# A change to a kernel

A Trainium2 kernel in raw Bass. Each change is traced through the code before it is run; then its result is given, and at the end why.

## The inputs

From the reference program:

~~~python
kernel_name = 'mk_gnn_resnorm_d1_gnn_r32_07c37c'
_drawn_inputs = setup_inputs
def setup_inputs(seed: int=0):
    np.random.seed(seed)
    _w = jnp.asarray
    def _rec_inputs():
        import jax
        import jax.numpy as jnp
        _gk = jax.random.key(seed)
        x = -0.000202 + 1 * jax.random.normal(jax.random.fold_in(_gk, 1), (50000, 128), jnp.float32)
        src = jax.random.randint(jax.random.fold_in(_gk, 2), (25000,), 0, 50000, jnp.int32)
        dst = jnp.minimum((50000 * jax.random.uniform(jax.random.fold_in(_gk, 3), (25000,)) ** 2.0).astype(jnp.int32), 49999)
        _o = jnp.argsort(dst, stable=True)
        src = src[_o]
        dst = dst[_o]
        return (x, src, dst)
    x, src, dst = _rec_inputs()
    def _L0_gnn_setup():
        import jax, jax.numpy as jnp
        import numpy as np
        N, E, D, H = (50000, 25000, 128, 4)
        DH = D // H
        BN_EPS = 1e-05
        key = jax.random.key(seed)
        ks = jax.random.split(key, 16)
        s = 0.02
        inp = {'x': jax.random.normal(ks[0], (N, D), dtype=jnp.float32), 'edge_index': jax.random.randint(ks[1], (2, E), 0, N, dtype=jnp.int64), 'Wk': jax.random.normal(ks[2], (D, D), dtype=jnp.float32) * s, 'bk': jnp.zeros((D,), jnp.float32), 'Wm': jax.random.normal(ks[3], (D, D), dtype=jnp.float32) * s, 'bm': jnp.zeros((D,), jnp.float32), 'Wq': jax.random.normal(ks[4], (D, D), dtype=jnp.float32) * s, 'bq': jnp.zeros((D,), jnp.float32), 'W1': jax.random.normal(ks[5], (D, D), dtype=jnp.float32) * s, 'b1': jnp.zeros((D,), jnp.float32), 'gamma': jnp.ones((D,), jnp.float32), 'beta': jnp.zeros((D,), jnp.float32), 'W2': jax.random.normal(ks[6], (D, D), dtype=jnp.float32) * s, 'b2': jnp.zeros((D,), jnp.float32)}
        return inp
    _L0_gnn_all = _L0_gnn_setup()
    _L0_gnn_in = {k: v for k, v in _L0_gnn_all.items() if k in ('Wk', 'bk', 'Wm', 'bm', 'Wq', 'bq', 'W1', 'b1', 'gamma', 'beta', 'W2', 'b2')}
    del _L0_gnn_all
    return {'x': x, 'src': src, 'dst': dst, 'L0_gnn_Wk': _L0_gnn_in['Wk'], 'L0_gnn_bk': _L0_gnn_in['bk'], 'L0_gnn_Wm': _L0_gnn_in['Wm'], 'L0_gnn_bm': _L0_gnn_in['bm'], 'L0_gnn_Wq': _L0_gnn_in['Wq'], 'L0_gnn_bq': _L0_gnn_in['bq'], 'L0_gnn_W1': _L0_gnn_in['W1'], 'L0_gnn_b1': _L0_gnn_in['b1'], 'L0_gnn_gamma': _L0_gnn_in['gamma'], 'L0_gnn_beta': _L0_gnn_in['beta'], 'L0_gnn_W2': _L0_gnn_in['W2'], 'L0_gnn_b2': _L0_gnn_in['b2']}
def setup_inputs(seed=0):
    import zlib
    import numpy as np
    out = dict(_drawn_inputs(seed))
    spreads = {'L0_gnn_bk': (0.0, 0.8),
     'L0_gnn_bm': (0.0, 0.1),
     'L0_gnn_bq': (0.0, 0.8),
     'L0_gnn_b1': (0.0, 0.8),
     'L0_gnn_gamma': (1.0, 0.547),
     'L0_gnn_beta': (0.0, 0.503),
     'L0_gnn_b2': (0.0, 0.1)}
    factors = {'L0_gnn_Wk': 8.0, 'L0_gnn_Wq': 8.0}
    for name, (base, spread) in spreads.items():
        noise = np.random.default_rng([zlib.crc32(name.encode()), seed]).standard_normal(out[name].shape)
        drawn = base * np.exp(spread * noise) if base else spread * noise
        out[name] = jnp.asarray(drawn.astype(out[name].dtype))
    for name, factor in factors.items():
        out[name] = (out[name] * factor).astype(out[name].dtype)
    return out
~~~

## The kernel

This version passes the check below. Parts that the changes do not touch are left out, as marked.

~~~python
import math
from contextlib import ExitStack
import concourse.bass as bass
from concourse import mybir
F32 = mybir.dt.float32
BF16 = mybir.dt.bfloat16
I32 = mybir.dt.int32
U16 = mybir.dt.uint16
ALU = mybir.AluOpType
ACT = mybir.ActivationFunctionType
AX = mybir.AxisListType
N = 50000
E = 25000
D = 128
H = 4
DH = D // H
EPS = 1e-5
P = 128
TILES = -(-E // P)
U = 7
GROUPS = TILES // U
PAIRS = GROUPS // 2
GW = U * P
ROWS = TILES * P
SORT = 256
SR = TILES // 2
LP = E // SORT
NPP = 390
CN = 13
CHUNKS = NPP // CN
RINGD = 6
CW = CN * D
TAIL = N - P * NPP
LOW = -1.0e30
SKIP = 100000
HALF = N // 2
def build(nc, x, src, dst, Wk, bk, Wm, bm, Wq, bq, W1, b1, gamma, beta, W2, b2, y, DEBUG=None):
    ctx = ExitStack()
    with ctx:
        def sb(name, shape, dt=F32):
            return ctx.enter_context(nc.sbuf_tensor(name, shape, dt))
        def sem(name):
            return ctx.enter_context(nc.semaphore(name))
        xdst_d = nc.dram_tensor("xdst_d", [GROUPS, P, GW], F32).ap()
        scores_d = nc.dram_tensor("scores_d", [ROWS, H], F32).ap()
        alpha_d = nc.dram_tensor("alpha_d", [ROWS, H], F32).ap()
        same_d = nc.dram_tensor("same_d", [P * SORT], BF16).ap()
# ... lines 48 to 51 left out
        wk, wq, wm, w1, w2 = (sb(n, [P, D]) for n in ("wk", "wq", "wm", "w1", "w2"))
# ... lines 53 to 60 left out
        big = sb("big", [P, ROWS])
# ... lines 62 to 66 left out
        rows = sb("rows", [P, 2, GW])
        ringA = sb("ringA", [P, 2, GW])
        ringB = sb("ringB", [P, 2, GW])
        flags = sb("flags", [P, 2, GW + 2], BF16)
        small = sb("small", [P, 2, U * H])
        sc = sb("sc", [P, TILES * H])
        gs = sb("gs", [P, H, TILES])
# ... lines 74 to 76 left out
        lnst = sb("lnst", [P, RINGD, CN * 6])
        lnsm = sb("lnsm", [P, RINGD, 8, CN])
        room = sb("room", [P, RINGD * CW])
        used = [0]
        def take(n):
            used[0] += n
            assert used[0] <= RINGD * CW
            return room[:, used[0] - n:used[0]]
# ... lines 85 to 99 left out
        xin = [room[:, i * CW:(i + 1) * CW] for i in range(RINGD)]
        PS = [ctx.enter_context(nc.psum_tensor(f"ps{i}", [P, 1024], F32)) for i in range(4)]
        pace = {n: sem(f"pace_{n}") for n in ("sp", "pool", "act", "dve", "pe")}
# ... lines 103 to 107 left out
        dve_step, act_step, pe_step, pool_step = sem("dve_step"), sem("act_step"), sem("pe_step"), sem("pool_step")
# ... lines 109 to 136 left out
        weights_ready = sem("weights_ready")
        a_out = [sem(f"a_out{h}") for h in range(2)]
        alpha_in = sem("alpha_in")
        f_in = [sem(f"f_in{h}") for h in range(2)]
        o_made = sem("o_made")
        o_turned = sem("o_turned")
        run_sums = sem("run_sums")
        h_made = sem("h_made")
        h_kept = sem("h_kept")
# ... lines 146 to 152 left out
        d_in = [sem(f"d_in{i}") for i in range(RINGD)]
        d_out = [sem(f"d_out{i}") for i in range(RINGD)]
        d_added, d_var, d_sd, d_scale, d_done = (sem(f"d_{n}") for n in ("added", "var", "sd", "scale", "done"))
        tail_in, tail_out = sem("tail_in"), sem("tail_out")
        e_in = [sem(f"e_in{h}") for h in range(2)]
        e_relu, e_made, e_read, e_var, e_sd, e_scale, e_done = (
            sem(f"e_{n}") for n in ("relu", "made", "read", "var", "sd", "scale", "done"))
        e_out = [sem(f"e_out{h}") for h in range(2)]
        def hold(eng, name, s, value):
            if isinstance(value, int):
                if value > 0:
                    eng.wait_ge(s, value)
            else:
                eng.wait_ge(s, value)
                eng.sem_inc(pace[name], 1)
        class Steps:
            def __init__(self, eng, name, s):
                self.eng, self.name, self.sem, self.n, self.local = eng, name, s, 0, 0
            def __call__(self, ins):
                ins.then_inc(self.sem, 1)
                self.local += 1
            def skip(self, n):
                self.eng.sem_inc(self.sem, n)
                self.local += n
            def settle(self):
                hold(self.eng, self.name, self.sem, self.n + self.local)
            def loop(self, eng, first, last, body):
                self.n, self.local = self.n + self.local, 0
                start = self.n
                body(first)
                self.settle()
                once = self.local
                self.local = 0
                with eng.Fori(first + 1, last) as i:
                    self.n = start + once + (i - (first + 1)) * once
                    body(i)
                    self.settle()
                    assert self.local == once, (self.local, once)
                self.n, self.local = start + (last - first) * once, 0
        def group(t, g):
            return t[:, bass.ds(g * GW, GW)]
        block = ctx.enter_context(nc.Block())
        @block.sync
        def _(sp):
# ... lines 197 to 210 left out
            def save(i):
                for h in range(2):
                    hold(sp, "sp", kd_in[h], (i + 1) * 16 * U)
                    sp.dma_start(xdst_d[bass.ds(2 * i + h, 1), :, :].rearrange("o p n -> (o p) n"),
                                 rows[:, h, :]).then_inc(kd_saved[h], 16)
            save(0)
            with sp.Fori(1, PAIRS) as i:
                save(i)
            sp.wait_ge(s_kept, GROUPS)
            sp.dma_start(scores_d.rearrange("(p t) h -> p (t h)", p=P), sc[:, :]).then_inc(scores_out, 16)
            for h in range(2):
                sp.wait_ge(a_out[h], 16 * U * PAIRS)
            sp.dma_start(sc[:, :], alpha_d.rearrange("(p t) h -> p (t h)", p=P)).then_inc(alpha_in, 16)
            sp.wait_ge(marks_out, 16)
            def load_marks(i):
                for h in range(2):
                    g = 2 * i + h
                    hold(sp, "sp", h_kept, g - 1)
                    sp.dma_start(flags[:, h, 0:GW + 1],
                                 same_d[bass.ds(g * GW, GW + 1)].partition_broadcast(P)).then_inc(f_in[h], 16)
            load_marks(0)
            with sp.Fori(1, PAIRS) as i:
                load_marks(i)
            xv = x[0:P * NPP, :].rearrange("(p n) d -> p (n d)", p=P)
            sp.wait_ge(weights_ready, 2)
            def dense(i):
                for k in range(RINGD):
                    hold(sp, "sp", d_out[k], i * 16)
                    sp.dma_start(xin[k], xv[:, bass.ds((RINGD * i + k) * CW, CW)]).then_inc(d_in[k], 16)
            dense(0)
            with sp.Fori(1, CHUNKS // RINGD) as i:
                dense(i)
            sp.wait_ge(d_out[0], 16 * (CHUNKS // RINGD))
            sp.dma_start(xin[0][0:TAIL, 0:D], x[P * NPP:N, :]).then_inc(tail_in, 16)
            def load_rows(i):
                for h in range(2):
                    g = 2 * i + h
                    hold(sp, "sp", e_done, g - 1)
                    sp.dma_start(ringB[:, h, :],
                                 xdst_d[bass.ds(g, 1), :, :].rearrange("o p n -> (o p) n")).then_inc(e_in[h], 16)
            for h in range(2):
                sp.wait_ge(kd_saved[h], 16 * PAIRS)
            load_rows(0)
            with sp.Fori(1, PAIRS) as i:
                load_rows(i)
            for k in range(RINGD):
                sp.wait_ge(d_out[k], 16 * (CHUNKS // RINGD))
            sp.wait_ge(tail_out, 16)
            for h in range(2):
                sp.wait_ge(e_out[h], 16 * U * PAIRS)
        @block.gpsimd
        def _(pool):
# ... lines 263 to 294 left out
            def ahead(index, i, h, extra=None):
                g = 2 * i + h
                step(pool.tensor_copy(stage[:, h, :], index[:, bass.ds(g * U, U)]))
                if extra is not None:
                    step(pool.tensor_copy(small[:, h, :], extra[:, bass.ds(g * U * H, U * H)]))
                step.settle()
            def gather(i, h, table, index, out, width, done):
                ahead(index, i, h)
                for k in range(U):
                    pool.indirect_dma_start(
                        out=out[:, h, k * width:(k + 1) * width], out_offset=None, in_=table,
                        in_offset=bass.IndirectOffsetOnAxis(ap=stage[:, h, k:k + 1], axis=0)).then_inc(done[h], 16)
            pool.wait_ge(indexed, 1)
            def keys(i):
                for h in range(2):
                    hold(pool, "pool", kd_turned, 2 * i + h - 1)
                    hold(pool, "pool", kd_saved[h], i * 16)
                    gather(i, h, x[:, :], dst_i, rows, D, kd_in)
            step.loop(pool, 0, PAIRS, keys)
            pool.wait_ge(kd_turned, GROUPS)
            for h in range(2):
                pool.wait_ge(kd_saved[h], 16 * PAIRS)
            def scores(i):
                for h in range(2):
                    hold(pool, "pool", qs_turned, 2 * i + h - 1)
                    gather(i, h, x[:, :], src_i, rows, D, qs_in)
# ... lines 321 to 324 left out
            def by_src(i):
                for h in range(2):
                    hold(pool, "pool", g_kept, 2 * i + h - 1)
                    gather(i, h, scores_d[:, :], row_i, small, H, g_in)
# ... lines 329 to 331 left out
            def to_dst(i):
                for h in range(2):
                    hold(pool, "pool", a_out[h], i * 16 * U)
                    ahead(row_i, i, h, gsf)
                    for k in range(U):
                        pool.indirect_dma_start(
                            out=alpha_d[:, :], out_offset=bass.IndirectOffsetOnAxis(ap=stage[:, h, k:k + 1], axis=0),
                            in_=small[:, h, k * H:(k + 1) * H], in_offset=None).then_inc(a_out[h], 16)
# ... lines 340 to 343 left out
            def weigh(i):
                for h in range(2):
                    g = 2 * i + h
                    hold(pool, "pool", o_turned, g - 1)
                    pool.tensor_tensor(ringA[:, h, :].rearrange("p (n d) -> p n d", d=DH),
                                       group(big, g).rearrange("p (n d) -> p n d", d=DH),
                                       sc[:, bass.ds(g * U * H, U * H)].unsqueeze(2).to_broadcast([P, U * H, DH]),
                                       ALU.mult).then_inc(o_made, 1)
# ... lines 352 to 355 left out
            def add(i):
                for k in range(RINGD):
                    hold(pool, "pool", d_in[k], (i + 1) * 16)
                    v = xin[k].rearrange("p (n d) -> p n d", d=D)
                    pool.tensor_tensor(v, v, rest[:, :].unsqueeze(1).to_broadcast([P, CN, D]),
                                       ALU.add).then_inc(d_added, 1)
# ... lines 362 to 364 left out
            pool.wait_ge(tail_in, 16)
            pool.tensor_tensor(xin[0][0:TAIL, 0:D], xin[0][0:TAIL, 0:D], rest[0:TAIL, :], ALU.add).then_inc(d_added, 1)
            for k in range(RINGD):
                pool.wait_ge(d_out[k], 16 * (CHUNKS // RINGD))
            pool.wait_ge(tail_out, 16)
            def finals(i):
                for h in range(2):
                    hold(pool, "pool", e_out[h], i * 16 * U)
                    ahead(out_i, i, h)
                    hold(pool, "pool", e_done, 2 * i + h + 1)
                    for k in range(U):
                        pool.indirect_dma_start(
                            out=y[:, :], out_offset=bass.IndirectOffsetOnAxis(ap=stage[:, h, k:k + 1], axis=0),
                            in_=rows[:, h, k * D:(k + 1) * D], in_offset=None,
                            bounds_check=N - 1, oob_is_err=False).then_inc(e_out[h], 16)
            step.loop(pool, 0, PAIRS, finals)
        @block.scalar
        def _(act):
            step = Steps(act, "act", act_step)
            act.wait_ge(biases_in, 16 * 7)
            def keys(i):
                for h in range(2):
                    g = 2 * i + h
                    hold(act, "act", kd_turned, g + 1)
                    hold(act, "act", k_made, g - 1)
                    act.activation(ringA[:, h, :], PS[0][:, 0:GW], ACT.Identity).then_inc(kx_ready, 1)
                    hold(act, "act", k_made, g + 1)
                    act.activation(group(big, g), PS[1][:, 0:GW], ACT.Identity, bias=bkc[:, 0:1]).then_inc(k_kept, 1)
            keys(0)
            with act.Fori(1, PAIRS) as i:
                keys(i)
            act.wait_ge(k_made, GROUPS)
            def scores(i):
                for h in range(2):
                    g = 2 * i + h
                    hold(act, "act", qs_turned, g + 1)
                    hold(act, "act", m_made, g - 1)
                    act.activation(ringA[:, h, :], PS[0][:, 0:GW], ACT.Identity).then_inc(qx_ready, 1)
            scores(0)
            with act.Fori(1, PAIRS) as i:
# ... lines 405 to 407 left out
            def square(i):
                for h in range(2):
                    g = 2 * i + h
                    hold(act, "act", h_kept, g + 1)
                    step.settle()
                    step(act.activation(rows[:, h, :], group(big, g), ACT.Square,
                                        accum_out=sums[:, 1, bass.ds(g, 1)]))
                    act.sem_inc(pace["act"], 1)
# ... lines 416 to 421 left out
            act.activation(bn[:, 8:9], bn[:, 7:8], ACT.Relu).then_inc(bn_rest, 1)
            def normalise(n, k, p, data, out, done):
                for j in range(n):
                    ins = act.activation(out[0:p, j * D:(j + 1) * D], data[0:p, j * D:(j + 1) * D], ACT.Identity,
                                         bias=lnsm[0:p, k, 6, j:j + 1], scale=lnsm[0:p, k, 5, j:j + 1])
                ins.then_inc(done, 1)
            def root(n, k, p, sd):
                act.activation(lnsm[0:p, k, 4, 0:n], lnsm[0:p, k, 3, 0:n], ACT.Sqrt, scale=1.0 / D,
                               bias=epsc[0:p, 0:1]).then_inc(sd, 1)
            yv = y[0:P * NPP, :].rearrange("(p n) d -> p (n d)", p=P)
            def store(c, k):
                hold(act, "act", d_scale, c + 1)
                normalise(CN, k, P, xin[k], xin[k], d_done)
                hold(act, "act", d_done, c + 1)
                act.dma_start(yv[:, bass.ds(c * CW, CW)], xin[k]).then_inc(d_out[k], 16)
            def dense(i):
                for k in range(RINGD):
                    c = RINGD * i + k
                    hold(act, "act", d_var, c + 1)
                    root(CN, k, P, d_sd)
                    if not isinstance(c, int) or c > 0:
                        store(c - 1, (k - 1) % RINGD)
            dense(0)
            with act.Fori(1, CHUNKS // RINGD) as i:
                dense(i)
            store(CHUNKS - 1, RINGD - 1)
            act.wait_ge(d_var, CHUNKS + 1)
            root(1, 0, TAIL, d_sd)
            act.wait_ge(d_scale, CHUNKS + 1)
            normalise(1, 0, TAIL, xin[0], xin[0], d_done)
            act.wait_ge(d_done, CHUNKS + 1)
            act.dma_start(y[P * NPP:N, :], xin[0][0:TAIL, 0:D]).then_inc(tail_out, 16)
            def relu(g, h):
                hold(act, "act", e_made, g - 1)
                act.activation(ringA[:, h, :], group(big, g), ACT.Relu, bias=bn[:, 7:8],
                               scale=bn[:, 5:6]).then_inc(e_relu, 1)
            def edge_root(g, h):
                hold(act, "act", e_var, g + 1)
                root(U, h, P, e_sd)
            def final(g, h, scattered):
                hold(act, "act", e_scale, g + 1)
                hold(act, "act", e_out[h], scattered * 16 * U)
                normalise(U, h, P, ringB[:, h, :], rows[:, h, :], e_done)
            relu(0, 0)
            relu(1, 1)
            edge_root(0, 0)
            with act.Fori(1, PAIRS) as i:
                for h in range(2):
                    g = 2 * i + h
                    relu(g, h)
                    edge_root(g - 1, 1 - h)
                    final(g - 2, h, i - 1)
            edge_root(GROUPS - 1, 1)
            final(GROUPS - 2, 0, PAIRS - 1)
            final(GROUPS - 1, 1, PAIRS - 1)
        @block.vector
        def _(dve):
            step = Steps(dve, "dve", dve_step)
            def two(view, w):
                return view.rearrange("p (n two s) -> p n two s", two=2, s=w)
            def exchange(a, b, w):
                ia, ib = two(a, w), two(b, w)
                step.settle()
                step(dve.tensor_tensor(ib[:, :, 0, :], ia[:, :, 0, :], ia[:, :, 1, :], ALU.min))
                step(dve.tensor_tensor(ib[:, :, 1, :], ia[:, :, 0, :], ia[:, :, 1, :], ALU.max))
                return b, a
            def mirror(a, b, w):
                ia, ib = two(a, w), two(b, w)
                step.settle()
                step(dve.tensor_tensor(ib[:, :, 0, :], ia[:, :, 0, :], ia[:, :, 1, ::-1], ALU.min))
                step(dve.tensor_tensor(ib[:, :, 1, :], ia[:, :, 0, ::-1], ia[:, :, 1, :], ALU.max))
                return b, a
            def sign(a, b, col):
                step.settle()
                step(dve.tensor_scalar(b, a, signs[:, col:col + 1], None, ALU.mult))
                return b, a
# ... lines 498 to 538 left out
            def high(values, tmp1, tmp2, out):
                step.settle()
                step(dve.tensor_scalar(tmp1, values, float(HALF), None, ALU.is_ge))
                step(dve.tensor_scalar(tmp2, values, 2.0, -float(2 * HALF + 32767), ALU.mult, ALU.add))
                step.settle()
                step(dve.tensor_tensor(tmp1, tmp1, tmp2, ALU.mult))
                step.settle()
                step(dve.tensor_scalar(tmp2, values, -1.0, float(HALF + 32895), ALU.mult, ALU.add))
                step.settle()
                step(dve.tensor_tensor(out, tmp1, tmp2, ALU.add))
# ... lines 549 to 561 left out
            def mark(same, n):
                dve.sem_inc(sorted_keys, 1)
                step(dve.tensor_tensor(same[:, 1:SORT], key1[:, 1:SORT], key1[:, 0:SORT - 1], ALU.is_equal))
                dve.wait_ge(shifted, 2 * n + 1)
                step(dve.tensor_tensor(same[:, 0:1], key1[:, 0:1], PS[0][:, 0:1], ALU.is_equal))
                step.settle()
                dve.sem_inc(marks, 1)
                dve.wait_ge(shifted, 2 * n + 2)
                rows_ = P if n == 0 else SR
                step(dve.tensor_copy(same[0:rows_, SORT:SORT + 1], PS[0][0:rows_, 2:3]))
                step.settle()
# ... lines 573 to 657 left out
            def take_scores(i):
                for h in range(2):
                    g = 2 * i + h
                    hold(dve, "dve", g_in[h], (i + 1) * 16 * U)
                    dve.tensor_copy(gs[:, :, bass.ds(g * U, U)],
                                    small[:, h, :].rearrange("p (t h) -> p h t", h=H)).then_inc(g_kept, 1)
# ... lines 664 to 667 left out
            K = H + 1
# ... lines 669 to 704 left out
            def forward(count, data, mask, start, op0, op1, whole):
                step.settle()
                for j in range(count):
                    step(dve.tensor_tensor_scan(fwds[j], mask, data[j], start, op0, op1))
                cross(count, False, lambda j: fwds[j][:, SORT - 1:SORT], whole, start, op0, op1)
                for j in range(count):
                    step(dve.tensor_tensor_scan(fwds[j], mask, data[j], carry[0:SR, j:j + 1], op0, op1))
                step.settle()
            def backward(count, whole):
                for j in range(count):
                    step(dve.scalar_tensor_tensor(fwds[j], sn_, 0.0, fwds[j], ALU.is_equal, ALU.mult))
                step.settle()
                for j in range(count):
                    step(dve.tensor_tensor_scan(bwds[j][:, ::-1], sn_[:, ::-1], fwds[j][:, ::-1], 0.0,
                                                ALU.mult, ALU.add))
                cross(count, True, lambda j: bwds[j][:, 0:1], whole, 0.0, ALU.mult, ALU.add)
                for j in range(count):
                    step(dve.tensor_tensor_scan(bwds[j][:, ::-1], sn_[:, ::-1], fwds[j][:, ::-1],
                                                carry[0:SR, j:j + 1], ALU.mult, ALU.add))
                step.settle()
# ... lines 725 to 752 left out
            def scan(g, h, i):
                hold(dve, "dve", o_turned, g + 1)
                hold(dve, "dve", f_in[h], i * 16)
                hold(dve, "dve", h_made, g - 1)
                hold(dve, "dve", run_sums, g)
                first = isinstance(g, int) and g == 0
                dve.tensor_tensor_scan(ringB[:, h, :], flags[:, h, 0:GW], PS[0][:, 0:GW],
                                       0.0 if first else ringB[:, 1 - h, GW - 1:GW],
                                       ALU.mult, ALU.add).then_inc(run_sums, 1)
            def keep(g, h):
                hold(dve, "dve", h_made, g + 1)
                dve.scalar_tensor_tensor(group(big, g), flags[:, h, 1:GW + 1], 0.0, PS[1][:, 0:GW],
                                         ALU.is_equal, ALU.mult,
                                         accum_out=sums[:, 0, bass.ds(g, 1)]).then_inc(h_kept, 1)
            scan(0, 0, 1)
            with dve.Fori(1, PAIRS) as i:
                for h in range(2):
                    g = 2 * i + h
                    keep(g - 2, h)
                    scan(g - 1, 1 - h, i + h)
            scan(GROUPS - 1, 1, PAIRS)
            keep(GROUPS - 2, 0)
            keep(GROUPS - 1, 1)
            dve.wait_ge(squares, 1)
            dve.wait_ge(h_kept, GROUPS)
            step(dve.tensor_reduce(bn[:, 0:2], sums[:, :, :], AX.X, ALU.add))
            step.settle()
# ... lines 780 to 798 left out
            step.settle()
            dve.sem_inc(rest_ready, 1)
            def moments(n, k, p, data, var):
                s = lnst[0:p, k, 0:6 * n].rearrange("p (n s) -> p n s", s=6)
                q = lnsm[0:p, k]
                for j in range(n):
                    step(dve.bn_stats(lnst[0:p, k, 6 * j:6 * j + 6], data[0:p, j * D:(j + 1) * D]))
                step.settle()
                step(dve.tensor_tensor(q[:, 0, 0:n], s[:, :, 1], s[:, :, 4], ALU.add))
                step(dve.tensor_tensor(q[:, 1, 0:n], s[:, :, 1], s[:, :, 4], ALU.subtract))
                step(dve.tensor_tensor(q[:, 2, 0:n], s[:, :, 2], s[:, :, 5], ALU.add))
                step.settle()
                step(dve.tensor_tensor(q[:, 1, 0:n], q[:, 1, 0:n], q[:, 1, 0:n], ALU.mult))
                step.settle()
                dve.scalar_tensor_tensor(q[:, 3, 0:n], q[:, 1, 0:n], D / 4.0, q[:, 2, 0:n],
                                         ALU.mult, ALU.add).then_inc(var, 1)
            def factors(n, k, p, ready):
                q = lnsm[0:p, k]
                step(dve.reciprocal(q[:, 5, 0:n], q[:, 4, 0:n]))
                step.settle()
                dve.scalar_tensor_tensor(q[:, 6, 0:n], q[:, 0, 0:n], -0.5, q[:, 5, 0:n],
                                         ALU.mult, ALU.mult).then_inc(ready, 1)
            def dense(i):
                for k in range(RINGD):
                    c = RINGD * i + k
                    hold(dve, "dve", d_added, c + 1)
                    hold(dve, "dve", d_done, c - RINGD + 1)
                    moments(CN, k, P, xin[k], d_var)
                    if isinstance(c, int) and c == 0:
                        step.skip(1)
                    else:
                        hold(dve, "dve", d_sd, c)
                        factors(CN, (k - 1) % RINGD, P, d_scale)
            step.loop(dve, 0, CHUNKS // RINGD, dense)
            dve.wait_ge(d_sd, CHUNKS)
            factors(CN, RINGD - 1, P, d_scale)
            dve.wait_ge(d_added, CHUNKS + 1)
            dve.wait_ge(d_done, CHUNKS)
            moments(1, 0, TAIL, xin[0], d_var)
            dve.wait_ge(d_sd, CHUNKS + 1)
            factors(1, 0, TAIL, d_scale)
            dve.wait_ge(d_done, CHUNKS + 1)
            def edges(i):
                for h in range(2):
                    g = 2 * i + h
                    if isinstance(g, int) and g == 0:
                        step.skip(1)
                    else:
                        hold(dve, "dve", e_sd, g)
                        factors(U, 1 - h, P, e_scale)
                    hold(dve, "dve", e_in[h], (i + 1) * 16)
                    z = ringB[:, h, :]
                    zv = z.rearrange("p (n d) -> p n d", d=D)
                    step(dve.tensor_tensor(zv, zv, b2r[:, :].unsqueeze(1).to_broadcast([P, U, D]), ALU.add))
                    step.settle()
                    hold(dve, "dve", e_made, g + 1)
                    dve.tensor_tensor(z, z, PS[h][:, 0:GW], ALU.add).then_inc(e_read, 1)
                    hold(dve, "dve", e_read, g + 1)
                    hold(dve, "dve", e_done, g - 1)
                    moments(U, h, P, z, e_var)
            step.loop(dve, 0, PAIRS, edges)
            dve.wait_ge(e_sd, GROUPS)
            factors(U, 1, P, e_scale)
        @block.tensor
        def _(pe):
            pe.wait_ge(consts, 1)
            def wide(out, w, data):
                pe.matmul(out[:, 0:512], w[:, :], data[:, 0:512], start=True, stop=True)
                return pe.matmul(out[:, 512:GW], w[:, :], data[:, 512:GW], start=True, stop=True)
            def flip(out, data):
                for k in range(U):
                    last = pe.transpose(out[:, k * P:(k + 1) * P], data[:, k * P:(k + 1) * P], ident[:, :])
                return last
            def after_sort(n):
                pe.wait_ge(sorted_keys, n + 1)
                if n:
                    pe.wait_ge(kx_ready, GROUPS)
                    pe.wait_ge(k_kept, GROUPS)
                pe.matmul(PS[0][:, 0:1], down[:, :], key1[:, SORT - 1:SORT], start=True, stop=True).then_inc(shifted, 1)
                pe.wait_ge(marks, 2 * n + 1)
# ... lines 879 to 892 left out
            def keys(i):
                for h in range(2):
                    g = 2 * i + h
                    hold(pe, "pe", kd_in[h], (i + 1) * 16 * U)
                    hold(pe, "pe", kx_ready, g)
                    flip(PS[0], rows[:, h, :]).then_inc(kd_turned, 1)
                    hold(pe, "pe", kx_ready, g + 1)
                    hold(pe, "pe", k_kept, g)
                    wide(PS[1], wk, ringA[:, h, :]).then_inc(k_made, 1)
            keys(0)
            with pe.Fori(1, PAIRS) as i:
# ... lines 904 to 906 left out
            def scores(i):
                for h in range(2):
                    g = 2 * i + h
                    hold(pe, "pe", qs_in[h], (i + 1) * 16 * U)
                    hold(pe, "pe", qx_ready, g)
                    flip(PS[0], rows[:, h, :]).then_inc(qs_turned, 1)
                    hold(pe, "pe", qx_ready, g + 1)
                    hold(pe, "pe", qk_ready, g)
                    wide(PS[1], wq, ringA[:, h, :]).then_inc(q_made, 1)
                    hold(pe, "pe", m_kept, g)
                    for k in range(U):
# ... lines 918 to 927 left out
            with pe.Fori(1, PAIRS) as i:
                scores(i)
            pe.wait_ge(g_kept, GROUPS)
            for h in range(H):
                for c in range(2):
# ... lines 933 to 953 left out
            pe.wait_ge(weights_ready, 1)
            def flip_sums(g, h):
                hold(pe, "pe", o_made, g + 1)
                hold(pe, "pe", run_sums, g)
                flip(PS[0], ringA[:, h, :]).then_inc(o_turned, 1)
            def first_layer(g, h):
                hold(pe, "pe", run_sums, g + 1)
                hold(pe, "pe", h_kept, g)
                wide(PS[1], w1, ringB[:, h, :]).then_inc(h_made, 1)
            flip_sums(0, 0)
            flip_sums(1, 1)
            first_layer(0, 0)
# ... lines 966 to 972 left out
            pe.matmul(PS[2][:, 0:D], bn[:, 8:9].to_broadcast([P, P]), w2[:, :], start=True, stop=True)\
              .then_inc(rest_made, 1)
            def edges(i):
                for h in range(2):
                    g = 2 * i + h
                    hold(pe, "pe", e_relu, g + 1)
                    hold(pe, "pe", e_read, g - 1)
                    for k in range(U):
                        last = pe.matmul(PS[h][:, k * D:(k + 1) * D], ringA[:, h, k * P:(k + 1) * P], w2[:, :],
                                         start=True, stop=True)
                    last.then_inc(e_made, 1)
# ... lines 984 to 986 left out
_NAMES = ["x", "src", "dst", "L0_gnn_Wk", "L0_gnn_bk", "L0_gnn_Wm", "L0_gnn_bm", "L0_gnn_Wq", "L0_gnn_bq",
          "L0_gnn_W1", "L0_gnn_b1", "L0_gnn_gamma", "L0_gnn_beta", "L0_gnn_W2", "L0_gnn_b2"]
def kernel(**inputs):
# ... lines 990 to 994 left out
    for name in _NAMES:
        a = np.ascontiguousarray(inputs[name])
        arrays[f"in_{name}"] = a
        args.append(nc.dram_tensor(f"in_{name}", a.shape, mybir.dt.from_np(a.dtype), kind="ExternalInput").ap())
    y = nc.dram_tensor("y", (N, D), F32, kind="ExternalOutput").ap()
# ... lines 1000 to 1002 left out
~~~

## The check

Each version is built for the chip and then run in the instruction-level simulator with its race detector on. The run must end, and the outputs must be finite and agree with the reference within bounds. A version can fail by a data race, a semaphore race, a deadlock, NaN or inf, wrong values, a read of memory that it has not written, or a refusal by the build. The simulator fills memory that was never written with NaN and refuses most reads of bytes that still belong to an earlier tile.

## Change 1, to the kernel above

~~~diff
--- before.py
+++ after.py
@@ -20,6 +20,7 @@
 U = 7
 GROUPS = TILES // U
 PAIRS = GROUPS // 2
+QUADS = GROUPS // 4
 GW = U * P
 ROWS = TILES * P
 SORT = 256
@@ -30,6 +31,7 @@
 CHUNKS = NPP // CN
 RINGD = 6
 CW = CN * D
+CA = 9
 TAIL = N - P * NPP
 LOW = -1.0e30
 SKIP = 100000
@@ -67,7 +69,7 @@
         rows = sb("rows", [P, 2, GW])
         ringA = sb("ringA", [P, 2, GW])
         ringB = sb("ringB", [P, 2, GW])
-        flags = sb("flags", [P, 2, GW + 2], BF16)
+        flags = sb("flags", [P, 4, GW + 2], BF16)
         small = sb("small", [P, 2, U * H])
         sc = sb("sc", [P, TILES * H])
         gs = sb("gs", [P, H, TILES])
@@ -137,7 +139,7 @@
         weights_ready = sem("weights_ready")
         a_out = [sem(f"a_out{h}") for h in range(2)]
         alpha_in = sem("alpha_in")
-        f_in = [sem(f"f_in{h}") for h in range(2)]
+        f_in = [sem(f"f_in{h}") for h in range(4)]
         o_made = sem("o_made")
         o_turned = sem("o_turned")
         run_sums = sem("run_sums")
@@ -153,8 +155,9 @@
         d_in = [sem(f"d_in{i}") for i in range(RINGD)]
         d_out = [sem(f"d_out{i}") for i in range(RINGD)]
         d_added, d_var, d_sd, d_scale, d_done = (sem(f"d_{n}") for n in ("added", "var", "sd", "scale", "done"))
+        d_part = sem("d_part")
         tail_in, tail_out = sem("tail_in"), sem("tail_out")
-        e_in = [sem(f"e_in{h}") for h in range(2)]
+        e_in = [sem(f"e_in{h}") for h in range(4)]
         e_relu, e_made, e_read, e_var, e_sd, e_scale, e_done = (
             sem(f"e_{n}") for n in ("relu", "made", "read", "var", "sd", "scale", "done"))
         e_out = [sem(f"e_out{h}") for h in range(2)]
@@ -172,8 +175,11 @@
                 ins.then_inc(self.sem, 1)
                 self.local += 1
             def skip(self, n):
+                self.settle()
                 self.eng.sem_inc(self.sem, n)
                 self.local += n
+            def until(self, local):
+                hold(self.eng, self.name, self.sem, self.n + local)
             def settle(self):
                 hold(self.eng, self.name, self.sem, self.n + self.local)
             def loop(self, eng, first, last, body):
@@ -223,13 +229,13 @@
             sp.dma_start(sc[:, :], alpha_d.rearrange("(p t) h -> p (t h)", p=P)).then_inc(alpha_in, 16)
             sp.wait_ge(marks_out, 16)
             def load_marks(i):
-                for h in range(2):
-                    g = 2 * i + h
-                    hold(sp, "sp", h_kept, g - 1)
+                for h in range(4):
+                    g = 4 * i + h
+                    hold(sp, "sp", h_kept, g - 3)
                     sp.dma_start(flags[:, h, 0:GW + 1],
                                  same_d[bass.ds(g * GW, GW + 1)].partition_broadcast(P)).then_inc(f_in[h], 16)
             load_marks(0)
-            with sp.Fori(1, PAIRS) as i:
+            with sp.Fori(1, QUADS) as i:
                 load_marks(i)
             xv = x[0:P * NPP, :].rearrange("(p n) d -> p (n d)", p=P)
             sp.wait_ge(weights_ready, 2)
@@ -243,15 +249,18 @@
             sp.wait_ge(d_out[0], 16 * (CHUNKS // RINGD))
             sp.dma_start(xin[0][0:TAIL, 0:D], x[P * NPP:N, :]).then_inc(tail_in, 16)
             def load_rows(i):
-                for h in range(2):
-                    g = 2 * i + h
-                    hold(sp, "sp", e_done, g - 1)
-                    sp.dma_start(ringB[:, h, :],
+                for h in range(4):
+                    g = 4 * i + h
+                    hold(sp, "sp", e_done, g - 3)
+                    sp.dma_start(xin[h][:, 0:GW],
                                  xdst_d[bass.ds(g, 1), :, :].rearrange("o p n -> (o p) n")).then_inc(e_in[h], 16)
             for h in range(2):
                 sp.wait_ge(kd_saved[h], 16 * PAIRS)
+            for k in range(RINGD):
+                sp.wait_ge(d_out[k], 16 * (CHUNKS // RINGD))
+            sp.wait_ge(tail_out, 16)
             load_rows(0)
-            with sp.Fori(1, PAIRS) as i:
+            with sp.Fori(1, QUADS) as i:
                 load_rows(i)
             for k in range(RINGD):
                 sp.wait_ge(d_out[k], 16 * (CHUNKS // RINGD))
@@ -430,21 +439,19 @@
                                bias=epsc[0:p, 0:1]).then_inc(sd, 1)
             yv = y[0:P * NPP, :].rearrange("(p n) d -> p (n d)", p=P)
             def store(c, k):
+                hold(act, "act", d_var, c + 1)
+                root(CN, k, P, d_sd)
                 hold(act, "act", d_scale, c + 1)
-                normalise(CN, k, P, xin[k], xin[k], d_done)
+                normalise(CA, k, P, xin[k], xin[k], d_done)
                 hold(act, "act", d_done, c + 1)
+                hold(act, "act", d_part, c + 1)
                 act.dma_start(yv[:, bass.ds(c * CW, CW)], xin[k]).then_inc(d_out[k], 16)
             def dense(i):
                 for k in range(RINGD):
-                    c = RINGD * i + k
-                    hold(act, "act", d_var, c + 1)
-                    root(CN, k, P, d_sd)
-                    if not isinstance(c, int) or c > 0:
-                        store(c - 1, (k - 1) % RINGD)
+                    store(RINGD * i + k, k)
             dense(0)
             with act.Fori(1, CHUNKS // RINGD) as i:
                 dense(i)
-            store(CHUNKS - 1, RINGD - 1)
             act.wait_ge(d_var, CHUNKS + 1)
             root(1, 0, TAIL, d_sd)
             act.wait_ge(d_scale, CHUNKS + 1)
@@ -460,20 +467,22 @@
                 root(U, h, P, e_sd)
             def final(g, h, scattered):
                 hold(act, "act", e_scale, g + 1)
-                hold(act, "act", e_out[h], scattered * 16 * U)
-                normalise(U, h, P, ringB[:, h, :], rows[:, h, :], e_done)
-            relu(0, 0)
-            relu(1, 1)
-            edge_root(0, 0)
-            with act.Fori(1, PAIRS) as i:
-                for h in range(2):
-                    g = 2 * i + h
-                    relu(g, h)
-                    edge_root(g - 1, 1 - h)
-                    final(g - 2, h, i - 1)
-            edge_root(GROUPS - 1, 1)
-            final(GROUPS - 2, 0, PAIRS - 1)
-            final(GROUPS - 1, 1, PAIRS - 1)
+                hold(act, "act", e_out[h % 2], scattered * 16 * U)
+                normalise(U, h, P, xin[h], rows[:, h % 2, :], e_done)
+            def edges(i):
+                for h in range(4):
+                    g = 4 * i + h
+                    relu(g, h % 2)
+                    if not isinstance(g, int) or g > 0:
+                        edge_root(g - 1, (h - 1) % 4)
+                    if not isinstance(g, int) or g > 1:
+                        final(g - 2, (h - 2) % 4, 2 * i + h // 2 - 1)
+            edges(0)
+            with act.Fori(1, QUADS) as i:
+                edges(i)
+            edge_root(GROUPS - 1, 3)
+            final(GROUPS - 2, 2, PAIRS - 1)
+            final(GROUPS - 1, 3, PAIRS - 1)
         @block.vector
         def _(dve):
             step = Steps(dve, "dve", dve_step)
@@ -756,23 +765,28 @@
                 hold(dve, "dve", h_made, g - 1)
                 hold(dve, "dve", run_sums, g)
                 first = isinstance(g, int) and g == 0
-                dve.tensor_tensor_scan(ringB[:, h, :], flags[:, h, 0:GW], PS[0][:, 0:GW],
-                                       0.0 if first else ringB[:, 1 - h, GW - 1:GW],
+                r = h % 2
+                dve.tensor_tensor_scan(ringB[:, r, :], flags[:, h, 0:GW], PS[2 * r][:, 0:GW],
+                                       0.0 if first else ringB[:, 1 - r, GW - 1:GW],
                                        ALU.mult, ALU.add).then_inc(run_sums, 1)
             def keep(g, h):
                 hold(dve, "dve", h_made, g + 1)
-                dve.scalar_tensor_tensor(group(big, g), flags[:, h, 1:GW + 1], 0.0, PS[1][:, 0:GW],
+                dve.scalar_tensor_tensor(group(big, g), flags[:, h, 1:GW + 1], 0.0, PS[2 * (h % 2) + 1][:, 0:GW],
                                          ALU.is_equal, ALU.mult,
                                          accum_out=sums[:, 0, bass.ds(g, 1)]).then_inc(h_kept, 1)
-            scan(0, 0, 1)
-            with dve.Fori(1, PAIRS) as i:
-                for h in range(2):
-                    g = 2 * i + h
-                    keep(g - 2, h)
-                    scan(g - 1, 1 - h, i + h)
-            scan(GROUPS - 1, 1, PAIRS)
-            keep(GROUPS - 2, 0)
-            keep(GROUPS - 1, 1)
+            def run_group(i):
+                for h in range(4):
+                    g = 4 * i + h
+                    if not isinstance(g, int) or g > 1:
+                        keep(g - 2, (h - 2) % 4)
+                    if not isinstance(g, int) or g > 0:
+                        scan(g - 1, (h - 1) % 4, i + (h > 0))
+            run_group(0)
+            with dve.Fori(1, QUADS) as i:
+                run_group(i)
+            keep(GROUPS - 2, 2)
+            scan(GROUPS - 1, 3, QUADS)
+            keep(GROUPS - 1, 3)
             dve.wait_ge(squares, 1)
             dve.wait_ge(h_kept, GROUPS)
             step(dve.tensor_reduce(bn[:, 0:2], sums[:, :, :], AX.X, ALU.add))
@@ -799,11 +813,13 @@
             step.settle()
             dve.sem_inc(rest_ready, 1)
             def moments(n, k, p, data, var):
+                for j in range(n):
+                    step(dve.bn_stats(lnst[0:p, k, 6 * j:6 * j + 6], data[0:p, j * D:(j + 1) * D]))
+                step.settle()
+                small_moments(n, k, p, var)
+            def small_moments(n, k, p, var):
                 s = lnst[0:p, k, 0:6 * n].rearrange("p (n s) -> p n s", s=6)
                 q = lnsm[0:p, k]
-                for j in range(n):
-                    step(dve.bn_stats(lnst[0:p, k, 6 * j:6 * j + 6], data[0:p, j * D:(j + 1) * D]))
-                step.settle()
                 step(dve.tensor_tensor(q[:, 0, 0:n], s[:, :, 1], s[:, :, 4], ALU.add))
                 step(dve.tensor_tensor(q[:, 1, 0:n], s[:, :, 1], s[:, :, 4], ALU.subtract))
                 step(dve.tensor_tensor(q[:, 2, 0:n], s[:, :, 2], s[:, :, 5], ALU.add))
@@ -818,20 +834,66 @@
                 step.settle()
                 dve.scalar_tensor_tensor(q[:, 6, 0:n], q[:, 0, 0:n], -0.5, q[:, 5, 0:n],
                                          ALU.mult, ALU.mult).then_inc(ready, 1)
+            def finish(c, k, base):
+                hold(dve, "dve", d_sd, c + 1)
+                step(dve.reciprocal(lnsm[:, k, 5, :], lnsm[:, k, 4, :]))
+                step.until(base + 1)
+                dve.scalar_tensor_tensor(lnsm[:, k, 6, :], lnsm[:, k, 0, :], -0.5, lnsm[:, k, 5, :],
+                                         ALU.mult, ALU.mult).then_inc(d_scale, 1)
+                hold(dve, "dve", d_scale, c + 1)
+                for j in range(CA, CN):
+                    row = xin[k][:, j * D:(j + 1) * D]
+                    ins = dve.tensor_scalar(row, row, lnsm[:, k, 5, j:j + 1], lnsm[:, k, 6, j:j + 1],
+                                            ALU.mult, ALU.add)
+                    if j < CN - 1:
+                        step(ins)
+                ins.then_inc(d_part, 1)
+            OWN = CN + 4 + 1 + CN - CA - 1
+            def chunk(c, k):
+                first = isinstance(c, int) and c == 0
+                kp = (k - 1) % RINGD
+                base = step.local
+                s = lnst[:, kp, :].rearrange("p (n s) -> p n s", s=6)
+                q = lnsm[:, kp]
+                def stats(a, b):
+                    for j in range(a, b):
+                        step(dve.bn_stats(lnst[:, k, 6 * j:6 * j + 6], xin[k][:, j * D:(j + 1) * D]))
+                hold(dve, "dve", d_added, c + 1)
+                stats(0, 4)
+                if first:
+                    step.skip(3)
+                else:
+                    hold(dve, "dve", d_done, c - RINGD)
+                    step.until(base - OWN + CN + 4)
+                    step(dve.tensor_tensor(q[:, 0, :], s[:, :, 1], s[:, :, 4], ALU.add))
+                    step(dve.tensor_tensor(q[:, 1, :], s[:, :, 1], s[:, :, 4], ALU.subtract))
+                    step(dve.tensor_tensor(q[:, 2, :], s[:, :, 2], s[:, :, 5], ALU.add))
+                stats(4, 7)
+                if first:
+                    step.skip(1)
+                else:
+                    step.until(base + 7)
+                    step(dve.tensor_tensor(q[:, 1, :], q[:, 1, :], q[:, 1, :], ALU.mult))
+                stats(7, 10)
+                if not first:
+                    step.until(base + 11)
+                    dve.scalar_tensor_tensor(q[:, 3, :], q[:, 1, :], D / 4.0, q[:, 2, :],
+                                             ALU.mult, ALU.add).then_inc(d_var, 1)
+                stats(10, CN)
+                assert step.local == base + CN + 4
+                if first:
+                    step.skip(CN - CA)
+                else:
+                    finish(c - 1, kp, step.local)
+                assert step.local == base + OWN
             def dense(i):
                 for k in range(RINGD):
-                    c = RINGD * i + k
-                    hold(dve, "dve", d_added, c + 1)
-                    hold(dve, "dve", d_done, c - RINGD + 1)
-                    moments(CN, k, P, xin[k], d_var)
-                    if isinstance(c, int) and c == 0:
-                        step.skip(1)
-                    else:
-                        hold(dve, "dve", d_sd, c)
-                        factors(CN, (k - 1) % RINGD, P, d_scale)
+                    chunk(RINGD * i + k, k)
             step.loop(dve, 0, CHUNKS // RINGD, dense)
-            dve.wait_ge(d_sd, CHUNKS)
-            factors(CN, RINGD - 1, P, d_scale)
+            k = RINGD - 1
+            step.settle()
+            small_moments(CN, k, P, d_var)
+            finish(CHUNKS - 1, k, step.local)
             dve.wait_ge(d_added, CHUNKS + 1)
             dve.wait_ge(d_done, CHUNKS)
             moments(1, 0, TAIL, xin[0], d_var)
@@ -839,26 +901,25 @@
             factors(1, 0, TAIL, d_scale)
             dve.wait_ge(d_done, CHUNKS + 1)
             def edges(i):
-                for h in range(2):
-                    g = 2 * i + h
+                for h in range(4):
+                    g = 4 * i + h
                     if isinstance(g, int) and g == 0:
                         step.skip(1)
                     else:
                         hold(dve, "dve", e_sd, g)
-                        factors(U, 1 - h, P, e_scale)
+                        factors(U, (h - 1) % 4, P, e_scale)
                     hold(dve, "dve", e_in[h], (i + 1) * 16)
-                    z = ringB[:, h, :]
+                    z = xin[h][:, 0:GW]
                     zv = z.rearrange("p (n d) -> p n d", d=D)
                     step(dve.tensor_tensor(zv, zv, b2r[:, :].unsqueeze(1).to_broadcast([P, U, D]), ALU.add))
                     step.settle()
                     hold(dve, "dve", e_made, g + 1)
-                    dve.tensor_tensor(z, z, PS[h][:, 0:GW], ALU.add).then_inc(e_read, 1)
+                    dve.tensor_tensor(z, z, PS[h % 2][:, 0:GW], ALU.add).then_inc(e_read, 1)
                     hold(dve, "dve", e_read, g + 1)
-                    hold(dve, "dve", e_done, g - 1)
                     moments(U, h, P, z, e_var)
-            step.loop(dve, 0, PAIRS, edges)
+            step.loop(dve, 0, QUADS, edges)
             dve.wait_ge(e_sd, GROUPS)
-            factors(U, 1, P, e_scale)
+            factors(U, 3, P, e_scale)
         @block.tensor
         def _(pe):
             pe.wait_ge(consts, 1)
@@ -954,12 +1015,12 @@
             pe.wait_ge(weights_ready, 1)
             def flip_sums(g, h):
                 hold(pe, "pe", o_made, g + 1)
-                hold(pe, "pe", run_sums, g)
-                flip(PS[0], ringA[:, h, :]).then_inc(o_turned, 1)
+                hold(pe, "pe", run_sums, g - 1)
+                flip(PS[2 * h], ringA[:, h, :]).then_inc(o_turned, 1)
             def first_layer(g, h):
                 hold(pe, "pe", run_sums, g + 1)
-                hold(pe, "pe", h_kept, g)
-                wide(PS[1], w1, ringB[:, h, :]).then_inc(h_made, 1)
+                hold(pe, "pe", h_kept, g - 1)
+                wide(PS[2 * h + 1], w1, ringB[:, h, :]).then_inc(h_made, 1)
             flip_sums(0, 0)
             flip_sums(1, 1)
             first_layer(0, 0)
~~~

### Trace

1. Hunks in order.
   - QUADS = 28 // 4 = 7 and CA = 9 are added.
   - flags grows to 4 slots, +3592 bytes per partition. f_in and e_in grow to 4, and d_part is new.
   - Steps: skip settles first, and until waits for an earlier count.
   - SP: load_marks and load_rows run in quads, and load_rows targets `xin[h][:, 0:GW]`.
   - ACT: store takes over the root, normalises 9 of 13 rows and waits d_part. The edge loop runs in quads.
   - DVE: scan and keep use PS[0..3]. moments is split, chunk and finish are new, and edges runs in quads.
   - PE: flip_sums and first_layer write PS[2*h] and PS[2*h+1], with waits one group looser.

2. Space. The visible tensors (big 100352, three rings 21504, room 39936, flags 7184 and smaller ones) come to about 182 KB. The rest is not printed, so no total can be formed. The growth is 3.5 KiB.

3. Marks. Does a load overwrite flags in use? Group g goes to slot g mod 4, after `hold(sp, "sp", h_kept, g - 3)`, so keep(g-4) has finished, and scan(g-4) was earlier on DVE. In run_group(i), h = 0 scans group 4i-1 in slot 3 and needs i loads. h > 0 needs i+1, and `i + (h > 0)` gives both. The last scan, group 27, uses slot 3 and QUADS = 7 loads. The highest element read of same_d is 27*896+897 = 25089, below 32768.

4. Scan order. Trip 0 issues scan0, keep0, scan1, keep1, scan2. Trip 6 ends keep25, scan26. Then come keep26, scan27, keep27, so every group occurs once. scan(g) waits run_sums g for the carried column and h_made g-1 before it rewrites ringB[g mod 2]. Both fit.

5. PSUM. Is the looser `hold(pe, "pe", run_sums, g - 1)` enough? flip(g) writes PS[2*(g mod 2)], last read by scan(g-2), and run_sums >= g-1 covers it. first_layer(g) writes PS[2*(g mod 2)+1], last read by keep(g-2), and h_kept >= g-1 covers that. Each PS tile is 4 KiB, two banks, so the four tiles share no bank. With flip0, flip1, first0 at the head, keep(g-2) needs only first(g-2), which needs only scan(g-2). There is no cycle here.

6. Earlier users of PS[2] and PS[3]. flip_sums(1) waits o_made 2, and weigh multiplies by sc reloaded from alpha_d, hence after the attention work that produced alpha. PE also waits weights_ready. Lines 933 to 953 and 725 to 752 are left out, so any reader there is not judged. The later `PS[2][:, 0:D]` matmul consumes bn[:, 8:9], made from sums after `dve.wait_ge(h_kept, GROUPS)`, hence after scan27 read PS[2].

7. The count in chunk. Steps are 4 stats, 3 sums, 3 stats, 1 square, 3 stats, 3 stats = 17 = CN+4. finish adds 1 reciprocal and 3 of its 4 tensor_scalars, giving 21. OWN = 13+4+1+13-9-1 = 21. Chunk 0 skips 3, 1 and 4, and also reaches 21. Six chunks give 126 in both bodies, so the loop assertion holds.

8. The until targets. For chunk 1, base = 21, and base-21+17 = 17 covers all stats of chunk 0 before its lnst slot is read. At k = 0 in the loop, base = 0 gives n-4, which is the previous trip's count 122 = 105+17. base+7 covers the three sums (steps 5 to 7) before the square. base+11 covers the square before the row 3 write. finish is called at local 17 and waits for 18, the reciprocal. Could these waits be met by different increments? dve_step is raised only by DVE, whose queue the Trainium skill states to be strict FIFO, and skip now settles before its sequencer-side sem_inc. Each value therefore has one source.

9. Reuse of lnsm. In chunk c, slot (c-1) mod 6 was last used by chunk c-7. `hold(dve, "dve", d_done, c - RINGD)` means chunks 0..c-7 are normalised by ACT, which is exact. The last finish(29) has only d_done >= 23 from chunk 29, while rows 5 and 6 of slot 5 belonged to chunk 23. Is that a hazard? finish waits d_sd 30, raised by root(29), which ACT issues after store(28) held d_done 29. That orders normalise(23) before the rewrite.

10. The split of a tile. ACT writes columns 0..1151 and DVE 1152..1663, so they are disjoint. bn_stats of the tile ended before d_var (step 8), hence before either write. The scalars in rows 5 and 6 are covered by `hold(dve, "dve", d_scale, c + 1)`. Two fp32 pointer scalars share a dtype, as the Trainium skill's Vector engine page asks. The DMA waits d_done and d_part, both at c+1, and a pending FIFO predecessor cannot outlast the last tensor_scalar.

11. Deadlock in dense. store(c) needs d_var c+1, raised in chunk(c+1), which needs add(c+1), whose load needs d_out of chunk c-5. store(c-5) needs only chunk(c-4). finish(c) waits d_sd c+1, given by store(c) right after d_var. For chunk 29, small_moments after the loop raises d_var to 30. The tail raises d_var and d_scale to 31, and d_done reaches 31. d_part stops at 30, and the tail does not wait on it.

12. Edge rows. load_rows now waits all d_out and tail_out, so xin is free. For reuse, e_done >= g-3 means final(g-4) has read its slot. The block drops `hold(dve, "dve", e_done, g - 1)`. Does moments(g) then overwrite lnsm slot h under final(g-4)? DVE has already waited e_in[h], whose load followed e_done g-3. The removed wait is replaced by that chain.

13. Edge ACT order. Trip 0 runs relu0; relu1, root0; relu2, root1, final0; relu3, root2, final1. final(g-2) needs factors(g-2), which DVE runs at the start of group g-1, after root(g-2). The scatter count `2 * i + h // 2 - 1` is the pair number of g-2: i=0, h=2 gives 0; i=3, h=1 (group 11) gives 5; i=6, h=3 (group 25) gives 12. The closing finals use 13. Rows keep parity slots, matching finals on Pool. PE writes PS[h] by parity after e_read g-1, and DVE reads PS[h % 2]. Slot 3 closes group 27 in factors.

14. Weighing. No printed line leaves an access unordered or a count off. The riskiest new access is the in-place DVE normalisation of columns 1152..1663 beside ACT and ahead of the store. `hold(act, "act", d_part, c + 1)` closes the store side, and the d_scale hold closes the scalar side. The residual doubt lies in hidden users of PS[2] and PS[3] and in the SBUF total. The forecast is a pass.

Verdict before the run: it passes the check (chance of passing: 84 in 100).

### Result

The version passed the check.

## Why change 1 passed

A near version failed with a data race:

~~~text
RaceCondition: Single-core race (core 0)
READ(lnst) without proper synchronization with prior op WRITE(lnst) which is DVE instruction #621, but this READ is only synchronized with DVE instructions through #620.
Prior Instruction I-3200 : DVE BNStats out=[dt.float32@lnst_set+54:[[468, 128], [1, 6]]] in=[dt.float32@room_set+1152:[[9984, 128], [1, 128]]]  update:S[dve_step]++1
Current Instruction I-3211 : DVE TensorTensor wait:S[dve_step]>=748 out=[dt.float32@lnsm_set:[[624, 128], [1, 13]]] in=[dt.float32@lnst_set+1:[[468, 128], [6, 13]], dt.float32@lnst_set+4:[[468, 128], [6, 13]]] op=AluOpType.add  update:S[dve_step]++1
~~~

From that version to this one:

~~~diff
--- before.py
+++ after.py
@@ -176,4 +176,5 @@
                 self.local += 1
             def skip(self, n):
+                self.settle()
                 self.eng.sem_inc(self.sem, n)
                 self.local += n
~~~

The place where it could break is the padded first chunk. In `chunk`, chunk 0 calls `step.skip(3)`, `step.skip(1)` and `step.skip(CN - CA)`, 3 + 1 + 4 = 8 increments, between BNStats. The rule, from the PSUM page, is that a sequencer-only semaphore increment waits for earlier instructions to be dispatched, not completed.

The near version, whose `skip` lacks `self.settle()`, shows it. I-3200 writes lnst+54 from room+1152, which is row j = 9 of slot 0 (54/6, 1152/128). I-3211 is chunk 1's first sum; its wait at 748 is the loop's start, 731, plus 17, from `step.until(base - OWN + CN + 4)`. With 8 increments possibly early, 17 − 8 = 9 BNStats are proven, j = 0 to 8. The tenth, j = 9, is the one named: #621 against "only synchronized with DVE instructions through #620".

`self.settle()` makes each skip wait for every earlier counted step. The last waits for 731 + 17 = 748 before adding 4, so all 13 BNStats are complete before chunk 1.

The kernel before the change was safe without that line: its dense `skip(1)` came after `moments` had settled its counted steps, and in `edges` it stood first in the body, after the tail's `factors` had settled its own.

On a chip. No chip run of this version is shown, and a pass in the simulator leaves that open.

The trace in hindsight. The forecast was right. Step 8 decided it: "skip now settles before its sequencer-side sem_inc". Step 14 nevertheless ranked the in-place normalisation as riskiest.

Step 3, "The highest element read of same_d is 27*896+897 = 25089": that is the exclusive end; the highest is 25088. Step 5, first(g-2) "needs only scan(g-2)": `first_layer` also holds h_kept >= g-3, so keep(g-4).

Step 6 rests on left-out lines for other users of PS[2] and PS[3]; step 5's loop order on PE is left out too. The pass settles the space total and those users for the build and simulator.

To carry over. When a change moves a sequencer-side `sem_inc` that pads a count in between engine instructions counted on the same semaphore, check that a wait for all earlier counted instructions stands before it. Otherwise subtract the padding from the value of a later wait by the same engine to see which instructions it still proves.
